# A change to a kernel

A Trainium2 kernel in raw Bass. Each change is traced through the code before it is run; then its result is given, and at the end why.

## The inputs

The reference program's inputs, by name, type and shape:

~~~text
x: float32 [64, 128, 128]
ctx_1024: float32 [64, 120, 128]
L0_xattn_Wq: float32 [128, 128]
L0_xattn_bq: float32 [128]
L0_xattn_Wk1: float32 [128, 128]
L0_xattn_bk1: float32 [128]
L0_xattn_Wk2: float32 [128, 128]
L0_xattn_bk2: float32 [128]
L0_xattn_Wv1: float32 [128, 128]
L0_xattn_bv1: float32 [128]
L0_xattn_Wv2: float32 [128, 128]
L0_xattn_bv2: float32 [128]
L0_xattn_Wo: float32 [128, 128]
L0_xattn_bo: float32 [128]
L0_xattn_g0: float32 [128]
L0_xattn_beta0: float32 [128]
L0_xattn_g1: float32 [128]
L0_xattn_beta1: float32 [128]
L0_ffn_ln_scale: float32 [128]
L0_ffn_ln_bias: float32 [128]
L0_ffn_gate_w: float32 [8, 128]
L0_ffn_Wg: float32 [8, 128, 256]
L0_ffn_Wu: float32 [8, 128, 256]
L0_ffn_Wd: float32 [8, 256, 128]
L0_ffn_sWg: float32 [128, 256]
L0_ffn_sWu: float32 [128, 256]
L0_ffn_sWd: float32 [256, 128]
L1_xattn_Wq: float32 [128, 128]
L1_xattn_bq: float32 [128]
L1_xattn_Wk: float32 [128, 128]
L1_xattn_bk: float32 [128]
L1_xattn_Wv: float32 [128, 128]
L1_xattn_bv: float32 [128]
L1_xattn_Wo: float32 [128, 128]
L1_xattn_bo: float32 [128]
L1_ffn_ln1_g: float32 [128]
L1_ffn_ln1_b: float32 [128]
L1_ffn_Wqkv: float32 [128, 384]
L1_ffn_bqkv: float32 [384]
L1_ffn_Wo: float32 [128, 128]
L1_ffn_bo: float32 [128]
L1_ffn_ln2_g: float32 [128]
L1_ffn_ln2_b: float32 [128]
L1_ffn_gate_w: float32 [128, 8]
L1_ffn_W1: float32 [8, 128, 512]
L1_ffn_b1: float32 [8, 512]
L1_ffn_W2: float32 [8, 512, 128]
L1_ffn_b2: float32 [8, 128]
L1_ffn_rW1: float32 [128, 512]
L1_ffn_rb1: float32 [512]
L1_ffn_rW2: float32 [512, 128]
L1_ffn_rb2: float32 [128]
L1_ffn_coef_w: float32 [128, 2]
L1_ffn_coef_b: float32 [2]
~~~

## The kernel

This version passes the check below. Parts that the changes do not touch are left out, as marked.

~~~python
from contextlib import ExitStack
import concourse.bass as bass
from concourse import mybir
F32 = mybir.dt.float32
BF16 = mybir.dt.bfloat16
I32 = mybir.dt.int32
ALU = mybir.AluOpType
ACT = mybir.ActivationFunctionType
AX = mybir.AxisListType
P = 128
D = 128
S2 = 120
H = 16
DH = D // H
QUAD = 32
HQ = QUAD // DH
EPS = 1e-5
E = 8
GROUP = 4
SLOT = D + 4
class Kernel:
    def __init__(self, nc, ctx, ins, out):
        self.nc, self.ctx, self.ins, self.out = nc, ctx, ins, out
        self.NB = ins["x"].shape[0]
        self.sems, self.sem_ctx = [], ExitStack()
    def sb(self, name, shape, dt=F32, ctx=None):
        return (ctx or self.ctx).enter_context(self.nc.sbuf_tensor(name, shape, dt))
    def psum(self, name, shape, ctx, dt=F32):
        return ctx.enter_context(self.nc.psum_tensor(name, shape, dt))
# ... lines 30 to 64 left out
    nc, ins, NB = k.nc, k.ins, k.NB
    k.x_res = k.sb("x_res", [P, NB, D])
    k.tmp_res = k.sb("tmp_res", [P, NB, D])
    k.vo_res = k.sb("vo_res", [P, NB, D])
    k.ident = k.sb("ident", [P, P])
    k.identb = k.sb("identb", [P, P], BF16)
# ... lines 71 to 195 left out
def build_context_attention(k):
    nc, ins, NB, w = k.nc, k.ins, k.NB, k.w
    SCALE = 1.0 / float(D) ** 0.5
    W = HQ * P
    CH = 4
    HC = H // 2
    HALF = 2 * CH
    with ExitStack() as ctx:
        sb = lambda n, s, dt=F32: k.sb(n, s, dt, ctx)
# ... lines 205 to 207 left out
        q_t = [sb(f"q_t{p}", [P, P]) for p in range(2)]
# ... lines 209 to 211 left out
        v_heads = [sb(f"v_heads{p}", [P, 2, H, QUAD]) for p in range(2)]
        probs = [sb(f"probs{p}", [P, 2, H, P]) for p in range(2)]
        maxima = sb("maxima", [P, 4, HQ], BF16)
# ... lines 215 to 218 left out
        scores = [k.psum(f"scores{i}", [P, 2, W], ctx) for i in range(2)]
# ... lines 220 to 238 left out
        def is_(b, n):
            return isinstance(b, int) and b == n
# ... lines 241 to 250 left out
        def _(pe):
# ... lines 252 to 257 left out
            def project(b, p):
                pe.wait_ge(s["xc_ready"], b + 1)
                pe.wait_ge(s["q_ready"], b)
                c_t = xc_t[p][:, P:P + S2]
                pe.matmul(qk[:, 0:P], w["L0_xattn_Wq"][:, :], xc_t[p][:, 0:P], start=True, stop=True)
                pe.matmul(qk[:, P:P + S2], w["L0_xattn_Wk1"][:, :], c_t, start=True, stop=True)
                pe.matmul(qk[:, 2 * P:2 * P + S2], w["L0_xattn_Wk2"][:, :], c_t,
                          start=True, stop=True).then_inc(s["qk_done"], 1)
# ... lines 266 to 274 left out
            def score(b, p, i):
                if i == 0:
                    pe.wait_ge(s["wide_ready"], b + 1)
                if not (is_(b, 0) and i < 4):
                    pe.wait_ge(s["probs_ready"], HALF * b + i - 3)
                q0 = QUAD * (i % 4)
                pe.matmul(bank(i), k_t[p][q0:q0 + QUAD, i // 4, :], q_wide[p][q0:q0 + QUAD, :, :],
                          start=True, stop=True).then_inc(s["scores_done"], 1)
            def shift(b, i):
                pe.wait_ge(s["max_ready"], HALF * b + i + 1)
                pe.matmul(bank(i), k.identb[0:S2, 0:S2],
                          maxima[0:S2, i % 4, :].unsqueeze(2).broadcast_to([S2, HQ, P]),
                          start=False, stop=True, skip_group_check=True).then_inc(s["shifted"], 1)
            def weigh(b, p, part):
                if part == 0:
                    pe.wait_ge(s["o_ready"], b)
                pe.wait_ge(s["v_heads_ready"], CH * b + part // 2 * 2 + 2)
                for n in (2 * part, 2 * part + 1):
                    for j in range(H // HQ):
                        h = HQ * j + n % HQ
                        mm = pe.matmul(pv[QUAD * j:QUAD * (j + 1), 0:P], v_heads[p][0:S2, n // HQ, h, :],
                                       probs[p][0:S2, n // HQ, h, :], start=(n == 0), stop=(n == 2 * HQ - 1))
                mm.then_inc(s["pv_done"] if part == 3 else s["pv_part"], 1)
# ... lines 298 to 305 left out
            def step(b, p):
                last, first = is_(b, NB - 1), is_(b, 0)
# ... lines 308 to 323 left out
            def last():
                turn_output(NB - 2)
                for part in range(4):
                    weigh(NB - 1, 1, part)
                turn_output(NB - 1)
# ... lines 329 to 335 left out
        def _(act):
# ... lines 337 to 343 left out
            def bias_qk(b, p):
                act.wait_ge(s["qk_done"], b + 1)
                if not (isinstance(b, int) and b < 2):
                    act.wait_ge(s["scores_done"], HALF * b - HALF)
                    act.wait_ge(s["v_done"], b - 1)
                    act.wait_ge(s["wide_ready"], b - 1)
# ... lines 350 to 354 left out
            def exponent(b, p, i):
                act.wait_ge(s["shifted"], HALF * b + i + 1)
                if i == 0 and not (isinstance(b, int) and b < 2):
                    act.wait_ge(s["pv_done"], b - 1)
                h0 = HQ * (i % 4)
                act.activation(probs[p][0:S2, i // 4, h0:h0 + HQ, :].rearrange("p h q -> p (h q)"), bank(i),
                               ACT.Exp, scale=SCALE).then_inc(s["probs_ready"], 1)
            def step(b, p):
                last = is_(b, NB - 1)
# ... lines 364 to 373 left out
        def _(pool):
            def spread(b, p):
                pool.wait_ge(s["q_ready"], b + 1)
                if not (isinstance(b, int) and b < 2):
                    pool.wait_ge(s["scores_done"], HALF * b - HALF)
                pool.tensor_tensor(q_wide[p][:, :, :], q_t[p][:, :].unsqueeze(1).broadcast_to([P, HQ, P]),
                                   k.headmask[:, :].unsqueeze(2).broadcast_to([P, HQ, P]),
                                   ALU.mult).then_inc(s["wide_ready"], 1)
            def scale_values(b, p, c):
                pool.wait_ge(s["rsums_ready"], CH * b + c + 1)
                if c == 0:
                    pool.wait_ge(s["v_ready"], b + 1)
                    if not (isinstance(b, int) and b < 2):
                        pool.wait_ge(s["pv_done"], b - 1)
# ... lines 388 to 399 left out
            def keep_queries(b, p):
                if not early(b):
                    pool.wait_ge(s["o_ready"], b - 1)
                pool.tensor_tensor(q_keep[p][:, :], q_t[p][:, :], k.zeros[:, 0:P], ALU.add).then_inc(s["q_kept"], 1)
            def step(b, p):
                last = is_(b, NB - 1)
# ... lines 406 to 413 left out
            for p in range(2):
                pool.memset(v_heads[p][:, :, :, :], 0.0).then_inc(s["zeroed"], 1)
            pool.wait_ge(s["zeroed"], 2)
            spread(0, 0)
            def last():
                scale_values(NB - 1, 1, 3)
                keep_queries(NB - 1, 1)
            all_sequences(pool, step, last)
        @block.vector
        def _(dve):
            def normalise(b, p):
                if not (isinstance(b, int) and b < 2):
                    dve.wait_ge(s["turned"], b - 1)
                dve.tensor_scalar(xn[p][:, :], k.x_res[:, b, :], k.mean[:, bass.ds(b, 1)], k.rstd[:, bass.ds(b, 1)],
                                  ALU.subtract, ALU.mult).then_inc(s["xn_ready"], 1)
            def bias_values(b, p):
                dve.wait_ge(s["v_done"], b + 1)
                if not (isinstance(b, int) and b < 2):
                    dve.wait_ge(s["v_heads_ready"], CH * b - CH)
# ... lines 433 to 436 left out
            def maximum(b, i):
                dve.wait_ge(s["scores_done"], HALF * b + i + 1)
                if not (is_(b, 0) and i < 4):
                    dve.wait_ge(s["shifted"], HALF * b + i - 3)
                dve.tensor_reduce(maxima[0:S2, i % 4, :], bank(i).rearrange("p (h q) -> p h q", q=P),
                                  AX.X, ALU.max, negate=True).then_inc(s["max_ready"], 1)
            def total(b, p, c):
                dve.wait_ge(s["probs_ready"], HALF * b + 2 * c + 2)
# ... lines 445 to 447 left out
                dve.wait_ge(s["sums_ready"], CH * b + c + 1)
                if not is_(b, 0):
                    dve.wait_ge(s["v_heads_ready"], CH * b + c - CH + 1)
                dve.reciprocal(rsums[0:S2, c, :], sums[0:S2, c % 2, :]).then_inc(s["rsums_ready"], 1)
            def add_queries(b, p):
                dve.wait_ge(s["pv_done"], b + 1)
                dve.wait_ge(s["o_turned"], b)
                dve.wait_ge(s["q_kept"], b + 1)
                dve.tensor_tensor(o_t[:, :], pv[:, 0:P], q_keep[p][:, :], ALU.add).then_inc(s["o_ready"], 1)
            def keep_output(b):
                dve.wait_ge(s["o_turned"], b + 1)
                dve.bn_stats(k.stats[:, b, :], vv[:, 3 * D:4 * D]).then_inc(s["stats"], 1)
                dve.tensor_copy(k.tmp_res[:, b, :], vv[:, 3 * D:4 * D]).then_inc(s["out_ready"], 1)
            def step(b, p):
                first, last = is_(b, 0), is_(b, NB - 1)
# ... lines 463 to 484 left out
            def last():
                total(NB - 1, 1, 3)
                add_queries(NB - 2, 0)
                keep_output(NB - 2)
                add_queries(NB - 1, 1)
                keep_output(NB - 1)
                dve.wait_ge(s["out_ready"], NB)
                dve.wait_ge(s["stats"], NB)
# ... lines 493 to 528 left out
def all_groups(eng, NB, step, peel=2):
# ... lines 530 to 538 left out
def build_context_output(k):
    nc, NB, w = k.nc, k.NB, k.w
    N = GROUP * D
    with ExitStack() as ctx:
        sb = lambda n, s, dt=F32: k.sb(n, s, dt, ctx)
# ... lines 544 to 549 left out
        s = {n: k.sem("o_" + n) for n in ("normed", "turned", "affine", "product", "relu", "sum", "back", "kept", "stats")}
        block = ctx.enter_context(nc.Block())
        @block.tensor
        def _(pe):
            def turn(g, p):
                pe.wait_ge(s["normed"], GROUP * (g + 1))
                if not early(g):
                    pe.wait_ge(s["affine"], g - 1)
                for n in range(GROUP):
                    mm = pe.transpose(turned[p][:, n * P:(n + 1) * P], normed[p][:, n, :], k.ident[:, :])
                mm.then_inc(s["turned"], 1)
            def multiply(g, p):
                pe.wait_ge(s["affine"], g + 1)
# ... lines 563 to 565 left out
            def turn_back(g, p):
# ... lines 567 to 570 left out
                for n in range(GROUP):
                    mm = pe.transpose(back[p][:, n * P:(n + 1) * P], r_t[p][:, n * P:(n + 1) * P], k.ident[:, :])
                mm.then_inc(s["back"], 1)
# ... lines 574 to 585 left out
        def _(act):
            def step(g, p):
# ... lines 588 to 590 left out
                act.activation(o_t[p][:, :], turned[p][:, :], ACT.Identity, bias=w["L0_xattn_beta0"][:, 0:1],
                               scale=w["L0_xattn_g0"][:, 0:1]).then_inc(s["affine"], 1)
# ... lines 593 to 609 left out
        def _(dve):
# ... lines 611 to 616 left out
            def finish(g, p):
# ... lines 618 to 620 left out
                dve.tensor_copy(group_of(k.tmp_res, g), back[p][:, :].rearrange("p (n d) -> p n d", d=D)).then_inc(s["kept"], 1)
# ... lines 622 to 626 left out
    nc, NB = k.nc, k.NB
# ... lines 628 to 666 left out
def build_prepare(k, m, columns, affine, gate_bias):
    nc, NB = k.nc, k.NB
# ... lines 669 to 671 left out
    with ExitStack() as ctx:
        sb = lambda n, s_, dt=F32: k.sb(m.name + n, s_, dt, ctx)
# ... lines 674 to 694 left out
        def _(pe):
            def logits(g, p):
# ... lines 697 to 699 left out
                for n in range(GROUP):
                    mm = pe.matmul(logit[p][:, n * n_cols:(n + 1) * n_cols], x_t[p][:, n, :], columns, start=True, stop=True)
                mm.then_inc(s["logits"], 1)
            def step(g, p):
# ... lines 704 to 706 left out
                for n in range(GROUP):
                    mm = pe.transpose(turned[p][:, n, :], xn[p][:, n, :], k.ident[:, :])
                mm.then_inc(s["turned"], 1)
# ... lines 710 to 714 left out
        def _(act):
            def step(g, p):
# ... lines 717 to 720 left out
                if affine:
                    act.activation(x_t[p][:, :, :], turned[p][:, :, :], ACT.Identity, bias=affine[1][:, 0:1],
                                   scale=affine[0][:, 0:1]).then_inc(s["copied"], 1)
                else:
                    act.activation(x_t[p][:, :, :], turned[p][:, :, :], ACT.Copy).then_inc(s["copied"], 1)
            all_groups(act, NB, step)
        if affine:
            @block.gpsimd
            def _(pool):
                def rows(t):
                    return t[:, :].unsqueeze(1).broadcast_to([P, GROUP, D])
                def step(g, p):
# ... lines 733 to 735 left out
                    pool.tensor_tensor(xa[p][:, :, :], xn[p][:, :, :], rows(affine[2]), ALU.mult).then_inc(s["scaled"], 1)
                    pool.wait_ge(s["scaled"], g + 1)
                    pool.tensor_tensor(xa[p][:, :, :], xa[p][:, :, :], rows(affine[3]), ALU.add).then_inc(s["moved"], 1)
                all_groups(pool, NB, step)
        @block.vector
        def _(dve):
            def keep(g, p):
                dve.wait_ge(s["copied"], g + 1)
                dve.tensor_scalar(group_of(k.tmp_res, g), x_t[p][:, :, :], 1.0, None, ALU.mult).then_inc(s["kept"], 1)
# ... lines 745 to 767 left out
def build_route(k, m, logit_bias):
    nc, NB, NT = k.nc, k.NB, m.tiles(k.NB)
    with ExitStack() as ctx:
        sb = lambda n, s_, dt=F32: k.sb(m.name + n, s_, dt, ctx)
        t0, t1, probs, counts = (sb(n, [P, NB, E]) for n in ("rt0", "rt1", "rprobs", "rcounts"))
        chosen = [sb(f"rchosen{j}", [P, NB, E]) for j in range(2)]
        both = sb("rboth", [P, NB, E], BF16)
# ... lines 775 to 784 left out
        ready, exp_done, counted = (k.sem(m.name + "r_" + n) for n in ("shifted", "exp_done", "counted"))
# ... lines 786 to 793 left out
        def _(act):
            act.wait_ge(ready, 1)
            act.activation(probs[:, :, :], t0[:, :, :], ACT.Exp).then_inc(exp_done, 1)
            if n_exp == 2:
                act.wait_ge(ready, 2)
                act.activation(k.coef[:, :, :], k.coef[:, :, :], ACT.Exp).then_inc(exp_done, 1)
# ... lines 800 to 805 left out
        def _(dve):
# ... lines 807 to 816 left out
            if n_exp == 2:
                C = k.logits[:, :, E:E + 2]
                do(dve.tensor_reduce(v[1][:, :], C, AX.X, ALU.max))
                TT(k.coef[:, :, :], C, v[1][:, :].unsqueeze(2).broadcast_to([P, NB, 2]), ALU.subtract).then_inc(ready, 1)
# ... lines 821 to 853 left out
            a, b_, shift = counts, t0, 1
            while shift < NB:
                dve.tensor_copy(b_[:, 0:shift, :], a[:, 0:shift, :]).then_inc(link.sem, 1)
# ... lines 857 to 863 left out
            ea, eb, shift = small[0], small[1], 1
            while shift < E:
                dve.tensor_copy(eb[:, 0:shift], ea[:, 0:shift]).then_inc(link.sem, 1)
# ... lines 867 to 885 left out
def build_dispatch(k, m, s_up, s_down, shared_bias=None):
    nc, NB = k.nc, k.NB
    RING = 4
    N = GROUP * P
    UP = s_up.shape[1] // P
    C = m.chunks
    with ExitStack() as ctx:
        sb = lambda n, s_, dt=F32: k.sb(m.name + n, s_, dt, ctx)
# ... lines 894 to 937 left out
        def _(pe):
# ... lines 939 to 943 left out
            def go_down(g_, p):
# ... lines 945 to 947 left out
                for n in range(GROUP):
                    for c in range(C):
                        mm = pe.matmul(result[p][:, n * D:(n + 1) * D], h_t[p][c][:, n * P:(n + 1) * P], s_down[:, c, :],
                                       start=(c == 0), stop=(c == C - 1))
                mm.then_inc(s["result"], 1)
# ... lines 953 to 1017 left out
def build_experts(k, m, up, down, up_bias=None, down_bias=None):
# ... lines 1019 to 1022 left out
    with ExitStack() as ctx:
        sb = lambda n, s_, dt=F32: k.sb(m.name + n, s_, dt, ctx)
# ... lines 1025 to 1043 left out
        def each(eng, step):
            for r in range(R):
                step(0, r)
            with eng.Fori(1, NR - 1) as n:
                for r in range(R):
                    step(n, r)
            for r in range(R):
                step(NR - 1, r)
# ... lines 1052 to 1093 left out
        def _(pe):
            def expert(at):
                return pe.value_load(k.slot_expert[0:1, bass.ds(slot(at), 1)], min_val=0, max_val=E - 1)
            def turn_x(at):
                n, r = at
                if r % QD == 0:
                    pe.wait_ge(loaded[r // QD], 16 * n + 16)
                if back2(at):
                    pe.wait_ge(s["x_ready"], slot(at) - 1)
                pe.transpose(turned[r % 2][:, 0:P], x_in[r // QD][:, r % QD, 0:D], k.ident[:, :]).then_inc(s["turned"], 1)
# ... lines 1104 to 1110 left out
            def turn_h(at):
# ... lines 1112 to 1115 left out
                for c in range(C):
                    mm = pe.transpose(h_turned[p][:, c * P:(c + 1) * P], h[p][:, c * P:(c + 1) * P], k.ident[:, :])
                mm.then_inc(s["h_turned"], 1)
            def go_down(at):
# ... lines 1120 to 1124 left out
                for c in range(C):
                    mm = pe.matmul(result[p][:, 0:D], h_t[p][:, c * P:(c + 1) * P], down[:, e, c, :],
                                   start=(c == 0), stop=(c == C - 1))
                mm.then_inc(s["result"], 1)
            def step(n, r):
                for d, work in ((1, turn_x), (0, go_up), (-1, turn_h), (-2, go_down)):
# ... lines 1131 to 1133 left out
            turn_x((0, 0))
            each(pe, step)
# ... lines 1136 to 1139 left out
        def _(act):
            def copy_x(at):
# ... lines 1142 to 1145 left out
                act.activation(x_t[p][:, :], turned[p][:, 0:P], ACT.Copy).then_inc(s["x_ready"], 1)
# ... lines 1147 to 1164 left out
            each(act, step)
        @block.vector
        def _(dve):
# ... lines 1168 to 1189 left out
            def close(at):
                n, r = at
                p, q = r % 2, r // QD
                e = expert(at) if down_bias is not None else None
                dve.wait_ge(s["result"], slot(at) + 1)
                if r % QD == 0 and not early(n, 1):
                    dve.wait_ge(stored[q], 16 * QD * n)
                if down_bias is not None:
                    op = dve.tensor_tensor(y[q][:, r % QD, :], result[p][:, 0:D], down_bias[:, e, :], ALU.add)
                else:
                    op = dve.tensor_copy(y[q][:, r % QD, :], result[p][:, 0:D])
                op.then_inc(s["y_ready"], 1)
            def step(n, r):
                for d, work in ((-1, copy_h), (0, open_), (-2, close)):
# ... lines 1204 to 1206 left out
            each(dve, step)
            copy_h((NR - 1, R - 1))
            close((NR - 1, R - 2))
            close((NR - 1, R - 1))
def build_combine(k, m, stats=True):
    nc, NB = k.nc, k.NB
    with ExitStack() as ctx:
# ... lines 1214 to 1216 left out
        s = {n: k.sem(m.name + "c_" + n) for n in ("first", "second", "stats")}
        taken = s["second" if m.top == 2 else "first"]
        block = ctx.enter_context(nc.Block())
        NG = NB // GROUP
        def each(eng, step):
            for r in range(RING):
                step(r, r, 0)
            with eng.Fori(1, NG // RING) as i:
                for r in range(RING):
                    step(RING * i + r, r, i)
        @block.sync
        def _(sp):
            def step(g, r, i):
                if not early(g, RING):
                    sp.wait_ge(taken, GROUP * (g - RING + 1))
                for j in range(m.top):
                    first = m.results_row(NB, j)
                    sp.dma_start(rows[r][j][:, :, :],
                                 k.results[bass.ds(g * (GROUP * P) + first, GROUP * P), :].rearrange("(n t) d -> t n d", t=P)
                                 ).then_inc(loaded[r], 16)
            each(sp, step)
        @block.vector
        def _(dve):
            def step(g, r, i):
                dve.wait_ge(loaded[r], 16 * m.top * i + 16 * m.top)
                for j in range(m.top):
                    done = s["first"] if j == 0 else s["second"]
# ... lines 1244 to 1253 left out
            each(dve, step)
            if stats:
                dve.wait_ge(s["stats"], NB)
def build_expert_layer_0(k):
    nc, ins = k.nc, k.ins
    m = Experts("m0_", 256, 2, 2, ACT.Silu)
    with ExitStack() as ctx:
# ... lines 1261 to 1265 left out
        scale = k.sb("m0_scale", [P, 1], F32, ctx)
# ... lines 1267 to 1273 left out
        loads = [(up[:, :, 0:256], ins["L0_ffn_Wg"].rearrange("e h i -> h e i")),
# ... lines 1275 to 1279 left out
                 (scale[:, :], column(ins["L0_ffn_ln_scale"])), (bias[:, :], column(ins["L0_ffn_ln_bias"]))]
        with ExitStack() as inner:
            ps = k.psum("m0_bias_ps", [P, 512], inner)
# ... lines 1283 to 1288 left out
            def _(dve):
                dve.wait_ge(loaded, 16 * len(loads))
                link(dve, dve.tensor_scalar(gate_scaled[:, :], gate[:, :], scale[:, 0:1], None, ALU.mult))
                link(dve, dve.tensor_copy(bias_wide[:, :], bias[:, 0:1].broadcast_to([P, P])))
# ... lines 1293 to 1305 left out
def build_correlation(k):
    nc, ins, NB = k.nc, k.ins, k.NB
    N = GROUP * P
    with ExitStack() as ctx:
        sb = lambda n, s_, dt=F32: k.sb(n, s_, dt, ctx)
# ... lines 1311 to 1317 left out
        xf = [sb(f"c_xf{p}", [P, N]) for p in range(2)]
# ... lines 1319 to 1327 left out
        x_spec, c_spec = k.psum("c_x_spec", [P, N], ctx), k.psum("c_c_spec", [P, N], ctx)
        q_spec, k_spec = k.psum("c_q_spec", [P, N], ctx), k.psum("c_k_spec", [P, N], ctx)
        power = k.psum("c_power", [P, 512], ctx)
        back = k.psum("c_back", [P, 512], ctx)
# ... lines 1332 to 1334 left out
        s = {n: k.sem("c_" + n) for n in ("ones_set", "normed", "x_spec", "c_spec", "xf", "cf", "q_spec", "k_spec", "kf",
                                          "product", "power", "spectrum", "corr", "shifted", "exp_done", "weighted", "turned", "turn_copied", "flipped", "twice", "stored")}
        loads = [(wq[:, :], ins["L1_xattn_Wq"]), (wk[:, :], ins["L1_xattn_Wk"]), (bq[:, :], ins["L1_xattn_bq"].unsqueeze(0)),
                 (bk[:, :], ins["L1_xattn_bk"].unsqueeze(0)), (dft[:, :], ins["c_dft"]), (inverse[:, :], ins["c_inverse"]),
                 (flip[:, :], ins["c_flip"]), (dft_sums[:, :, :], ins["c_dft_sums"].unsqueeze(0))]
# ... lines 1340 to 1354 left out
        def _(pe):
            def spectra(g, p):
                pe.wait_ge(s["normed"], GROUP * (g + 1))
                pe.wait_ge(s["xf"], g)
                for n in range(GROUP):
                    mm = pe.matmul(x_spec[:, n * P:(n + 1) * P], xn[p][:, n, :], dft[:, :], start=True, stop=True)
                mm.then_inc(s["x_spec"], 1)
                pe.wait_ge(cx_loaded[p], 8 * (g - p) + 16)
                pe.wait_ge(s["cf"], g)
                for n in range(GROUP):
                    mm = pe.matmul(c_spec[:, n * P:(n + 1) * P], cx[p][0:S2, n, :], dft[0:S2, :], start=True, stop=True)
                mm.then_inc(s["c_spec"], 1)
            def project(g, p):
                pe.wait_ge(s["cf"], g + 1)
                pe.wait_ge(s["kf"], g)
                pe.matmul(k_spec[:, :], wk[:, :], cf[p][:, :], start=True, stop=False)
                pe.matmul(k_spec[:, :], bk[:, :], dft_sums[:, 1, :].unsqueeze(1).broadcast_to([1, GROUP, P]),
                          start=False, stop=True).then_inc(s["k_spec"], 1)
                pe.wait_ge(s["xf"], g + 1)
                pe.wait_ge(s["product"], g)
                pe.matmul(q_spec[:, :], wq[:, :], xf[p][:, :], start=True, stop=False)
                pe.matmul(q_spec[:, :], bq[:, :], dft_sums[:, 0, :].unsqueeze(1).broadcast_to([1, GROUP, P]),
                          start=False, stop=True).then_inc(s["q_spec"], 1)
            def powers(g, p):
                pe.wait_ge(s["product"], g + 1)
                for n in range(GROUP):
                    mm = pe.matmul(power[:, bass.ds(GROUP * g + n, 1)], product[p][:, n, :], ones[:, :], start=True, stop=True)
                mm.then_inc(s["power"], 1)
            def step(g, p):
# ... lines 1384 to 1386 left out
                project(g, p)
# ... lines 1388 to 1394 left out
            pe.transpose(power[:, 0:NB], weight[:, :], k.ident[0:NB, 0:NB]).then_inc(s["turned"], 1)
# ... lines 1396 to 1398 left out
        def _(act):
            def step(g, p):
# ... lines 1401 to 1403 left out
                act.activation(xf[p][:, :], x_spec[:, :], ACT.Copy).then_inc(s["xf"], 1)
# ... lines 1405 to 1407 left out
                act.activation(kf[p][:, :], k_spec[:, :], ACT.Copy).then_inc(s["kf"], 1)
            all_groups(act, NB, step)
            act.wait_ge(s["shifted"], 1)
            act.activation(work[:, :], corr[:, :], ACT.Exp).then_inc(s["exp_done"], 1)
        @block.vector
        def _(dve):
# ... lines 1414 to 1446 left out
            dve.tensor_scalar(corr[:, :], corr[:, :], best[:, 0:1], None, ALU.subtract).then_inc(s["shifted"], 1)
# ... lines 1448 to 1456 left out
def build_roll(k):
    nc, ins, NB = k.nc, k.ins, k.NB
    N = GROUP * P
    with ExitStack() as ctx:
        roll = [k.sb(f"v_roll{p}", [P, GROUP, P], F32, ctx) for p in range(2)]
        bo_rows = k.sb("v_bo", [P, D], F32, ctx)
        rolled = [k.psum(f"v_rolled{p}", [P, N], ctx) for p in range(2)]
# ... lines 1464 to 1479 left out
        def _(pe):
            def step(g, p):
# ... lines 1482 to 1484 left out
                for n in range(GROUP):
                    mm = pe.matmul(rolled[p][:, n * D:(n + 1) * D], roll[p][0:S2, n, :], k.vo_res[0:S2, GROUP * g + n, :],
                                   start=True, stop=True)
                mm.then_inc(s["rolled"], 1)
            all_groups(pe, NB, step)
        @block.gpsimd
        def _(pool):
            def step(g, p):
                pool.tensor_tensor(group_of(k.x_res, g), group_of(k.x_res, g),
                                   bo_rows[:, :].unsqueeze(1).broadcast_to([P, GROUP, D]), ALU.add).then_inc(s["added"], 1)
# ... lines 1495 to 1503 left out
                dve.wait_ge(s["biased"], g + 1)
                for n in range(GROUP):
                    dve.bn_stats(k.stats[:, GROUP * g + n, :], k.x_res[:, GROUP * g + n, :]).then_inc(s["stats"], 1)
            all_groups(dve, NB, step)
            dve.wait_ge(s["stats"], NB)
def build_self_attention(k):
# ... lines 1510 to 1517 stand in the diff
        wqkv, wo = sb("s_wqkv", [P, 3 * D]), sb("s_wo", [P, D])
        gain, shift_ = sb("s_gain", [P, 1]), sb("s_shift", [P, 1])
        bq, bk = sb("s_bq", [P, 1]), sb("s_bk", [P, 1])
        bv_rows, bo_rows = sb("s_bv_rows", [P, D]), sb("s_bo_rows", [P, D])
        rstd12 = sb("s_rstd12", [P, NB])
        xn = [sb(f"s_xn{p}", [P, D]) for p in range(2)]
        xf = sb("s_xf", [P, D])
        xn_t = [sb(f"s_xn_t{p}", [P, P]) for p in range(2)]
        q_t = [sb(f"s_q_t{p}", [P, P]) for p in range(2)]
# ... lines 1527 to 1548 stand in the diff
        loads = [(wqkv[:, :], ins[P_ + "Wqkv"]), (wo[:, :], ins[P_ + "Wo"]), (gain[:, :], column(ins[P_ + "ln1_g"])),
                 (shift_[:, :], column(ins[P_ + "ln1_b"])), (bq[:, :], column(ins[P_ + "bqkv"][0:D])),
                 (bk[:, :], column(ins[P_ + "bqkv"][D:2 * D])), (bv_rows[:, :], row_broadcast(ins[P_ + "bqkv"][2 * D:3 * D], P)),
                 (bo_rows[:, :], row_broadcast(ins[P_ + "bo"], P))]
        block = ctx.enter_context(nc.Block())
        def each(eng, step, last):
            for b in (0, 1):
                step(b, b)
            with eng.Fori(1, NB // 2 - 1) as i:
                for p in (0, 1):
                    step(2 * i + p, p)
            for b in (NB - 2, NB - 1):
                step(b, b % 2)
# ... lines 1562 to 1569 stand in the diff
                sp.dma_start(to, of).then_inc(loaded, 16)
        @block.tensor
        def _(pe):
            def turn_x(b, p):
                pe.wait_ge(s["xn_ready"], b + 1)
                pe.wait_ge(s["v_ready"], b)
                pe.transpose(front[:, 3 * P:4 * P], xn[p][:, :], k.ident[:, :]).then_inc(s["turned"], 1)
            def project(b, p):
                pe.wait_ge(s["xn_t_ready"], b + 1)
# ... lines 1579 to 1654 stand in the diff
                output(NB - 1)
            pe.wait_ge(loaded, 16 * len(loads))
# ... lines 1657 to 1662 stand in the diff
            def affine(b, p):
                act.wait_ge(s["turned"], b + 1)
                if not early(b):
                    act.wait_ge(s["qkv_done"], b - 1)
                act.activation(xn_t[p][:, :], front[:, 3 * P:4 * P], ACT.Identity, bias=shift_[:, 0:1],
                               scale=gain[:, 0:1]).then_inc(s["xn_t_ready"], 1)
            def bias_qk(b, p):
                act.wait_ge(s["qkv_done"], b + 1)
                if not early(b):
                    act.wait_ge(s["scores_done"], CH * (b - 1))
# ... lines 1673 to 1712 stand in the diff
                pool.wait_ge(s["qk_ready"], b + 1)
                if not early(b):
                    pool.wait_ge(s["scores_done"], CH * (b - 1))
                pool.tensor_tensor(k_wide[p][:, :, :], k_t[p][:, :].unsqueeze(1).broadcast_to([P, HQ, P]),
                                   k.headmask[:, :].unsqueeze(2).broadcast_to([P, HQ, P]), ALU.mult).then_inc(s["wide_ready"], 1)
            def grow(b):
                pool.wait_ge(s["x2_ready"], b + 1)
                pool.tensor_tensor(k.x_res[:, b, :], k.x_res[:, b, :], k.tmp_res[:, b, :], ALU.add).then_inc(s["grown"], 1)
            def step(b, p):
                if not is_(b, NB - 1):
                    spread(b + 1, 1 - p)
                if not is_(b, 0):
                    grow(b - 1)
            for p in range(2):
                pool.memset(v_heads[p][:, :, :], 0.0).then_inc(s["zeroed"], 1)
            pool.wait_ge(s["zeroed"], 2)
            for p in range(2):
                first = v_heads[p][:, :, :]
                pool.memset(bass.AP(tensor=first.tensor, offset=first.offset + QUAD,
                                    ap=[list(first.ap[0]), [HQ * COL, H // HQ], [COL + 1, HQ]]), 1.0).then_inc(s["ones_set"], 1)
            pool.wait_ge(s["ones_set"], 2)
            spread(0, 0)
            each(pool, step, lambda: grow(NB - 1))
            pool.wait_ge(s["grown"], NB)
        @block.vector
        def _(dve):
            def normalise(b, p):
                if not early(b):
                    dve.wait_ge(s["turned"], b - 1)
                dve.tensor_scalar(xn[p][:, :], k.x_res[:, b, :], k.mean[:, bass.ds(b, 1)], rstd12[:, bass.ds(b, 1)],
                                  ALU.subtract, ALU.mult).then_inc(s["xn_ready"], 1)
            def bias_v(b, p):
                dve.wait_ge(s["qk_ready"], b + 1)
                if not early(b):
                    dve.wait_ge(s["pv_done"], b - 1)
                first = v_heads[p][:, :, :]
                blocks = bass.AP(tensor=first.tensor, offset=first.offset,
# ... lines 1750 to 1766 stand in the diff
                dve.tensor_copy(o_t[:, :], out_ps[:, 0:2 * P]).then_inc(s["o_ready"], 1)
            def mix(b):
                dve.wait_ge(s["o_turned"], b + 1)
                both = out_ps[:, 2 * P:4 * P].rearrange("p (j c) -> p j c", c=COL)
                dve.reciprocal(rsum[:, :].rearrange("p (j h) -> p j h", h=HQ), both[:, :, QUAD:QUAD + HQ]).then_inc(s["recip"], 1)
                dve.wait_ge(s["recip"], b + 1)
                dve.wait_ge(s["mixed_turned"], b)
                dve.tensor_tensor(mixed[:, :].rearrange("p (j h d) -> p j h d", h=HQ, d=DH),
                                  both[:, :, 0:QUAD].rearrange("p j (h d) -> p j h d", d=DH),
                                  rsum[:, :].rearrange("p (j h) -> p j h", h=HQ).unsqueeze(3).broadcast_to([P, H // HQ, HQ, DH]),
                                  ALU.mult).then_inc(s["mixed"], 1)
            def base(b):
                dve.tensor_scalar(xf[:, :], k.x_res[:, b, :], k.mean[:, bass.ds(b, 1)], k.rstd[:, bass.ds(b, 1)],
                                  ALU.subtract, ALU.mult).then_inc(s["xf_ready"], 1)
                dve.wait_ge(s["xf_ready"], b + 1)
                dve.tensor_tensor(xf[:, :], xf[:, :], bo_rows[:, :], ALU.add).then_inc(s["x2_biased"], 1)
# ... lines 1783 to 1812 stand in the diff
                close(NB - 1)
                dve.wait_ge(s["stats"], NB)
            link(dve, dve.tensor_tensor(rstd12[:, :], k.rstd[:, :], k.rstd2[:, :], ALU.mult))
            dve.wait_ge(loaded, 16 * len(loads))
            dve.wait_ge(s["ones_set"], 2)
            normalise(0, 0)
# ... lines 1819 to 1824 stand in the diff
    m = Experts("m1_", 512, 4, 1, ACT.Gelu)
    N_ = "L1_ffn_"
    with ExitStack() as ctx:
        sb = lambda n, s_, dt=F32: k.sb("m1_" + n, s_, dt, ctx)
        columns = sb("columns", [P, E + 2])
        gain, shift_, gain_rows, shift_rows = sb("gain", [P, 1]), sb("shift", [P, 1]), sb("gain_rows", [P, D]), sb("shift_rows", [P, D])
# ... lines 1831 to 1864 left out
    nc, NB = k.nc, k.NB
# ... lines 1866 to 1873 left out
def build(nc, ins, out):
    with ExitStack() as ctx:
# ... lines 1876 to 1891 left out
        k.sem_ctx.close()
def kernel(**inputs):
# ... lines 1894 to 1901 left out
    arrays["in_c_headmask"] = ((rows[:, None] % QUAD) // DH == np.arange(HQ)).astype(np.float32)
    NB = inputs["x"].shape[0]
# ... lines 1904 to 1923 left out
~~~

## The check

Each version is built for the chip and then run in the instruction-level simulator with its race detector on. The run must end, and the outputs must be finite and agree with the reference within bounds. A version can fail by a data race, a semaphore race, a deadlock, NaN or inf, wrong values, a read of memory that it has not written, or a refusal by the build. The simulator fills memory that was never written with NaN and refuses most reads of bytes that still belong to an earlier tile. The race detector takes semaphore waits and drains, with what follows from them, as order. Queue order serves between TensorE's matmuls and transposes, except in the row-tile case below; on another engine it does not order a compute instruction's write after an earlier compute instruction's read, whatever the distance. It also counts as data races, when nothing orders them, two engines on one PSUM bank and 32-partition quadrant, reads included; two matmuls from different row tiles of one tiling mode into one bank and quadrant; and two Pool instructions in which different Q7 cores both read or both write the same 16 partitions, the cores being counted from each operand's start partition. A wait on an engine's compute instruction covers its earlier compute instructions. Most reads of SBUF or PSUM bytes last written under another tensor's name are refused, padding included.

## Change 1, to the kernel above

~~~diff
--- before.py
+++ after.py
@@ -1510,8 +1510,7 @@
     nc, ins, NB = k.nc, k.ins, k.NB
     SCALE = 1.0 / float(DH) ** 0.5
     W = HQ * P
-    CH = 2
-    HC = H // 2
+    CH = H // HQ
     COL = 2 * QUAD
     with ExitStack() as ctx:
         sb = lambda n, s_, dt=F32: k.sb(n, s_, dt, ctx)
@@ -1527,22 +1526,22 @@
         k_t = [sb(f"s_k_t{p}", [P, P]) for p in range(2)]
         k_wide = [sb(f"s_k_wide{p}", [P, HQ, P]) for p in range(2)]
         v_heads = [sb(f"s_v_heads{p}", [P, H, COL]) for p in range(2)]
-        maxima = [sb(f"s_maxima{c}", [P, HC], BF16) for c in range(2)]
-        probs = [sb(f"s_probs{c}", [P, HC, P]) for c in range(2)]
-        probs_t = [sb(f"s_probs_t{c}", [P, HC, P]) for c in range(2)]
+        maxima = [sb(f"s_maxima{i}", [P, HQ], BF16) for i in range(CH)]
+        probs = [sb(f"s_probs{i}", [P, W]) for i in range(CH)]
+        probs_t = [sb(f"s_probs_t{i}", [P, W]) for i in range(CH)]
         o_t = sb("s_o_t", [P, 2 * P])
         rsum = sb("s_rsum", [P, H])
         mixed = sb("s_mixed", [P, D])
         mixed_t = sb("s_mixed_t", [P, P])
-        scores = [k.psum(f"s_scores{c}", [P, 2, W], ctx) for c in range(2)]
-        p_turned = k.psum("s_p_turned", [P, 2, W], ctx)
+        scores = [k.psum(f"s_scores{i}", [P, W], ctx) for i in range(CH)]
+        p_turned = [k.psum(f"s_p_turned{j}", [P, W], ctx) for j in range(2)]
         front = k.psum("s_front", [P, 512], ctx)
         out_ps = k.psum("s_out", [P, 512], ctx)
         loaded = k.sem("s_loaded")
         link = Chain(k.sem("s_chain"))
         s = {n: k.sem("s_" + n) for n in
              ("zeroed", "ones_set", "xn_ready", "xf_ready", "turned", "xn_t_ready", "qkv_done", "qk_ready", "v_ready", "wide_ready",
-              "scores_done", "max_ready", "shifted", "probs_ready", "p_turned", "p_copied_a", "p_copied_b", "pv_part", "pv_done",
+              "scores_done", "max_ready", "shifted", "probs_ready", "p_turned", "p_copied_even", "p_copied_odd", "pv_part", "pv_done",
               "o_ready", "o_turned", "recip", "mixed", "mixed_turned", "mixed_t_ready", "projected", "x2_ready",
               "x2_biased", "stats", "grown")}
         P_ = "L1_ffn_"
@@ -1562,8 +1561,6 @@
             last()
         def is_(b, n):
             return isinstance(b, int) and b == n
-        def before(b, c):
-            return (b, c - 1) if c else None if is_(b, 0) else (b - 1, CH - 1)
         @block.sync
         def _(sp):
             for to, of in loads:
@@ -1579,76 +1576,80 @@
                 pe.matmul(front[:, 0:P], wqkv[:, 0:D], xn_t[p][:, :], start=True, stop=True)
                 pe.matmul(front[:, P:2 * P], wqkv[:, D:2 * D], xn_t[p][:, :], start=True, stop=True)
                 pe.matmul(front[:, 2 * P:3 * P], xn_t[p][:, :], wqkv[:, 2 * D:3 * D], start=True, stop=True).then_inc(s["qkv_done"], 1)
-            def score(b, p, c):
-                pe.wait_ge(s["wide_ready"], b + 1)
+            def score(b, p, i):
+                if i == 0:
+                    pe.wait_ge(s["wide_ready"], b + 1)
                 if not is_(b, 0):
-                    pe.wait_ge(s["probs_ready"], CH * (b - 1) + c + 1)
-                for j in range(2):
-                    q0 = QUAD * (2 * c + j)
-                    mm = pe.matmul(scores[c][:, j, :], q_t[p][q0:q0 + QUAD, :], k_wide[p][q0:q0 + QUAD, :, :], start=True, stop=True)
-                mm.then_inc(s["scores_done"], 1)
-            def shift(b, c):
-                pe.wait_ge(s["max_ready"], CH * b + c + 1)
-                for j in range(2):
-                    mm = pe.matmul(scores[c][:, j, :], k.identb[:, :],
-                                   maxima[c][:, HQ * j:HQ * (j + 1)].unsqueeze(2).broadcast_to([P, HQ, P]),
-                                   start=False, stop=True, skip_group_check=True)
-                mm.then_inc(s["shifted"], 1)
-            def turn_p(b, c):
-                pe.wait_ge(s["probs_ready"], CH * b + c + 1)
-                pe.wait_ge(s["p_copied_a"], CH * b + c)
-                pe.wait_ge(s["p_copied_b"], CH * b + c)
-                for h in range(HC):
-                    mm = pe.transpose(p_turned[:, h // HQ, h % HQ * P:(h % HQ + 1) * P], probs[c][:, h, :], k.ident[:, :])
+                    pe.wait_ge(s["probs_ready"], CH * (b - 1) + i + 1)
+                q0 = QUAD * i
+                pe.matmul(scores[i][:, :], q_t[p][q0:q0 + QUAD, :], k_wide[p][q0:q0 + QUAD, :, :],
+                          start=True, stop=True).then_inc(s["scores_done"], 1)
+            def shift(b, i):
+                pe.wait_ge(s["max_ready"], CH * b + i + 1)
+                pe.matmul(scores[i][:, :], k.identb[:, :], maxima[i][:, :].unsqueeze(2).broadcast_to([P, HQ, P]),
+                          start=False, stop=True, skip_group_check=True).then_inc(s["shifted"], 1)
+            def turn_p(b, i):
+                pe.wait_ge(s["probs_ready"], CH * b + i + 1)
+                pe.wait_ge(s["p_copied_odd" if i % 2 else "p_copied_even"], 2 * b + i // 2)
+                for h in range(HQ):
+                    mm = pe.transpose(p_turned[i % 2][:, h * P:(h + 1) * P], probs[i][:, h * P:(h + 1) * P], k.ident[:, :])
                 mm.then_inc(s["p_turned"], 1)
             def weigh(b, p, c):
-                pe.wait_ge(s["p_copied_a"], CH * b + c + 1)
-                pe.wait_ge(s["p_copied_b"], CH * b + c + 1)
+                pe.wait_ge(s["p_copied_even"], 2 * b + c + 1)
+                pe.wait_ge(s["p_copied_odd"], 2 * b + c + 1)
                 if c == 0:
                     pe.wait_ge(s["v_ready"], b + 1)
-                    pe.wait_ge(s["x2_ready"], b)
+                    pe.wait_ge(s["o_ready"], b)
                 for h in range(HQ):
                     for half in range(2):
                         mm = pe.matmul(out_ps[COL * half:COL * (half + 1), c * P:(c + 1) * P],
-                                       v_heads[p][:, HQ * (2 * c + half) + h, :], probs_t[c][:, HQ * half + h, :],
+                                       v_heads[p][:, HQ * (2 * c + half) + h, :], probs_t[2 * c + half][:, h * P:(h + 1) * P],
                                        start=(h == 0), stop=(h == HQ - 1))
                 mm.then_inc(s["pv_done"] if c else s["pv_part"], 1)
             def turn_o(b):
                 pe.wait_ge(s["o_ready"], b + 1)
+                pe.wait_ge(s["x2_ready"], b)
                 for jj in range(2):
                     mm = pe.transpose(out_ps[:, (2 + jj) * P:(3 + jj) * P], o_t[:, jj * P:(jj + 1) * P], k.ident[:, :])
                 mm.then_inc(s["o_turned"], 1)
             def turn_mixed(b):
                 pe.wait_ge(s["mixed"], b + 1)
-                pe.transpose(out_ps[:, 0:P], mixed[:, :], k.ident[:, :]).then_inc(s["mixed_turned"], 1)
+                pe.transpose(out_ps[:, 2 * P:3 * P], mixed[:, :], k.ident[:, :]).then_inc(s["mixed_turned"], 1)
             def output(b):
                 pe.wait_ge(s["mixed_t_ready"], b + 1)
-                pe.matmul(out_ps[:, P:2 * P], mixed_t[:, :], wo[:, :], start=True, stop=True).then_inc(s["projected"], 1)
+                pe.matmul(out_ps[:, 3 * P:4 * P], mixed_t[:, :], wo[:, :], start=True, stop=True).then_inc(s["projected"], 1)
             def step(b, p):
                 last, first = is_(b, NB - 1), is_(b, 0)
-                score(b, p, 1)
+                score(b, p, 2)
+                shift(b, 0)
                 if not first:
-                    turn_p(b - 1, 1)
-                shift(b, 0)
+                    turn_p(b - 1, 3)
                 if not last:
-                    turn_x(b + 1, 1 - p)
+                    project(b + 1, 1 - p)
+                score(b, p, 3)
+                shift(b, 1)
+                turn_p(b, 0)
                 if not first:
                     weigh(b - 1, 1 - p, 1)
                 if not last:
-                    project(b + 1, 1 - p)
-                turn_p(b, 0)
+                    score(b + 1, 1 - p, 0)
+                shift(b, 2)
+                turn_p(b, 1)
                 if not first:
                     turn_o(b - 1)
-                shift(b, 1)
+                if not last:
+                    score(b + 1, 1 - p, 1)
                 if not first:
                     turn_mixed(b - 1)
-                if not last:
-                    score(b + 1, 1 - p, 0)
+                shift(b, 3)
+                turn_p(b, 2)
+                if not (last or is_(b, NB - 2)):
+                    turn_x(b + 2, p)
+                weigh(b, p, 0)
                 if not first:
                     output(b - 1)
-                weigh(b, p, 0)
             def last():
-                turn_p(NB - 1, 1)
+                turn_p(NB - 1, 3)
                 weigh(NB - 1, 1, 1)
                 turn_o(NB - 1)
                 turn_mixed(NB - 1)
@@ -1657,6 +1658,8 @@
             turn_x(0, 0)
             project(0, 0)
             score(0, 0, 0)
+            score(0, 0, 1)
+            turn_x(1, 1)
             each(pe, step, last)
         @block.scalar
         def _(act):
@@ -1673,40 +1676,39 @@
                     act.wait_ge(s["wide_ready"], b - 1)
                 act.activation(q_t[p][:, :], front[:, 0:P], ACT.Identity, bias=bq[:, 0:1])
                 act.activation(k_t[p][:, :], front[:, P:2 * P], ACT.Identity, bias=bk[:, 0:1]).then_inc(s["qk_ready"], 1)
-            def exponent(b, c):
-                act.wait_ge(s["shifted"], CH * b + c + 1)
+            def exponent(b, i):
+                act.wait_ge(s["shifted"], CH * b + i + 1)
                 if not is_(b, 0):
-                    act.wait_ge(s["p_turned"], CH * (b - 1) + c + 1)
-                act.activation(probs[c][:, :, :].rearrange("p h k -> p (h k)"),
-                               scores[c][:, :, :].rearrange("p j k -> p (j k)"), ACT.Exp, scale=SCALE).then_inc(s["probs_ready"], 1)
-            def copy_p(b, c):
-                act.wait_ge(s["p_turned"], CH * b + c + 1)
+                    act.wait_ge(s["p_turned"], CH * (b - 1) + i + 1)
+                act.activation(probs[i][:, :], scores[i][:, :], ACT.Exp, scale=SCALE).then_inc(s["probs_ready"], 1)
+            def copy_p(b, i):
+                act.wait_ge(s["p_turned"], CH * b + i + 1)
                 if not is_(b, 0):
-                    act.wait_ge(s["pv_done"] if c else s["pv_part"], b)
-                act.activation(probs_t[c][:, 0:HQ, :].rearrange("p h k -> p (h k)"), p_turned[:, 0, :], ACT.Copy).then_inc(s["p_copied_a"], 1)
+                    act.wait_ge(s["pv_done"] if i // 2 else s["pv_part"], b)
+                act.activation(probs_t[i][:, :], p_turned[0][:, :], ACT.Copy).then_inc(s["p_copied_even"], 1)
             def copy_mixed(b):
                 act.wait_ge(s["mixed_turned"], b + 1)
                 act.wait_ge(s["projected"], b)
-                act.activation(mixed_t[:, :], out_ps[:, 0:P], ACT.Copy).then_inc(s["mixed_t_ready"], 1)
+                act.activation(mixed_t[:, :], out_ps[:, 2 * P:3 * P], ACT.Copy).then_inc(s["mixed_t_ready"], 1)
             def step(b, p):
                 last, first = is_(b, NB - 1), is_(b, 0)
-                if not first:
-                    copy_p(b - 1, 1)
                 exponent(b, 0)
                 if not last:
-                    affine(b + 1, 1 - p)
                     bias_qk(b + 1, 1 - p)
+                exponent(b, 1)
                 copy_p(b, 0)
-                exponent(b, 1)
+                exponent(b, 2)
                 if not first:
                     copy_mixed(b - 1)
-            def last():
-                copy_p(NB - 1, 1)
-                copy_mixed(NB - 1)
+                exponent(b, 3)
+                copy_p(b, 2)
+                if not (last or is_(b, NB - 2)):
+                    affine(b + 2, p)
             act.wait_ge(loaded, 16 * len(loads))
             affine(0, 0)
             bias_qk(0, 0)
-            each(act, step, last)
+            affine(1, 1)
+            each(act, step, lambda: copy_mixed(NB - 1))
         @block.gpsimd
         def _(pool):
             def spread(b, p):
@@ -1750,17 +1752,17 @@
                                  ap=[list(first.ap[0]), [HQ * COL, H // HQ], [COL + DH, HQ], [1, DH]])
                 dve.tensor_tensor(blocks, front[:, 2 * P:3 * P].rearrange("p (j h d) -> p j h d", h=HQ, d=DH),
                                   bv_rows[:, :].rearrange("p (j h d) -> p j h d", h=HQ, d=DH), ALU.add).then_inc(s["v_ready"], 1)
-            def maximum(b, c):
-                dve.wait_ge(s["scores_done"], CH * b + c + 1)
+            def maximum(b, i):
+                dve.wait_ge(s["scores_done"], CH * b + i + 1)
                 if not is_(b, 0):
-                    dve.wait_ge(s["shifted"], CH * (b - 1) + c + 1)
-                dve.tensor_reduce(maxima[c][:, :], scores[c][:, :, :].rearrange("p j (h q) -> p (j h) q", q=P),
+                    dve.wait_ge(s["shifted"], CH * (b - 1) + i + 1)
+                dve.tensor_reduce(maxima[i][:, :], scores[i][:, :].rearrange("p (h q) -> p h q", q=P),
                                   AX.X, ALU.max, negate=True).then_inc(s["max_ready"], 1)
-            def copy_p(b, c):
-                dve.wait_ge(s["p_turned"], CH * b + c + 1)
+            def copy_p(b, i):
+                dve.wait_ge(s["p_turned"], CH * b + i + 1)
                 if not is_(b, 0):
-                    dve.wait_ge(s["pv_done"] if c else s["pv_part"], b)
-                dve.tensor_copy(probs_t[c][:, HQ:HC, :].rearrange("p h k -> p (h k)"), p_turned[:, 1, :]).then_inc(s["p_copied_b"], 1)
+                    dve.wait_ge(s["pv_done"] if i // 2 else s["pv_part"], b)
+                dve.tensor_copy(probs_t[i][:, :], p_turned[1][:, :]).then_inc(s["p_copied_odd"], 1)
             def copy_o(b):
                 dve.wait_ge(s["pv_done"], b + 1)
                 dve.wait_ge(s["o_turned"], b)
@@ -1783,30 +1785,35 @@
             def close(b):
                 dve.wait_ge(s["projected"], b + 1)
                 dve.wait_ge(s["x2_biased"], b + 1)
-                dve.tensor_tensor(k.tmp_res[:, b, :], out_ps[:, P:2 * P], xf[:, :], ALU.add).then_inc(s["x2_ready"], 1)
+                dve.tensor_tensor(k.tmp_res[:, b, :], out_ps[:, 3 * P:4 * P], xf[:, :], ALU.add).then_inc(s["x2_ready"], 1)
                 dve.wait_ge(s["x2_ready"], b + 1)
                 dve.bn_stats(k.stats[:, b, :], k.tmp_res[:, b, :]).then_inc(s["stats"], 1)
             def step(b, p):
                 last, first = is_(b, NB - 1), is_(b, 0)
+                maximum(b, 2)
                 if not first:
-                    copy_p(b - 1, 1)
-                maximum(b, 1)
-                if not first:
-                    copy_o(b - 1)
+                    copy_p(b - 1, 3)
+                if not (first or is_(b, 1)):
+                    base(b - 2)
+                    close(b - 2)
+                maximum(b, 3)
                 if not last:
                     bias_v(b + 1, 1 - p)
                 if not first:
+                    copy_o(b - 1)
+                if not (last or is_(b, NB - 2)):
+                    normalise(b + 2, p)
+                if not last:
+                    maximum(b + 1, 0)
+                copy_p(b, 1)
+                if not first:
                     mix(b - 1)
-                    base(b - 1)
-                copy_p(b, 0)
-                if not first:
-                    close(b - 1)
                 if not last:
-                    if not is_(b, NB - 2):
-                        normalise(b + 2, p)
-                    maximum(b + 1, 0)
+                    maximum(b + 1, 1)
             def last():
-                copy_p(NB - 1, 1)
+                copy_p(NB - 1, 3)
+                base(NB - 2)
+                close(NB - 2)
                 copy_o(NB - 1)
                 mix(NB - 1)
                 base(NB - 1)
@@ -1819,6 +1826,7 @@
             bias_v(0, 0)
             normalise(1, 1)
             maximum(0, 0)
+            maximum(0, 1)
             each(dve, step, last)
 def build_expert_layer_1(k):
     nc, ins, NB = k.nc, k.ins, k.NB
~~~

### Trace

1. The diff, hunk by hunk.
 - Constants: `CH` goes from 2 to `H // HQ` = 4, and `HC` is dropped.
 - Buffers: `maxima`, `probs` and `probs_t` become four tiles each. `scores` becomes four one-bank tensors, and `p_turned` becomes two. `p_copied_a/b` become `p_copied_even/odd`.
 - `before` is dropped.
 - PE: `score`, `shift` and `turn_p` work per chunk of four heads. `weigh` waits for `o_ready` instead of `x2_ready`, and the `x2_ready` wait moves to `turn_o`. `turn_mixed` and `output` move to columns 2P:3P and 3P:4P of `out_ps`. The step order is new, with `weigh(b, p, 0)` ahead of `output(b - 1)`.
 - PE prologue: adds `score(0, 0, 1)` and `turn_x(1, 1)`.
 - ACT: four `exponent` calls, `copy_p` for even chunks, `copy_mixed` from the new columns, `affine` two sequences ahead.
 - DVE: `maximum` per chunk, `copy_p` for odd chunks, `base`/`close` delayed to `b - 2`, a new prologue `maximum(0, 1)`.

2. Space and names. DH = 8, HQ = 4 and W = 512 fp32, which is 2 KiB, one bank. Scores take 4 banks, `p_turned` 2, `front` 1 and `out_ps` 1, so 8 of 8, as before. SBUF totals stay the same: four [P, 512] tiles replace two [P, 8, 128] tiles. Every printed use of `HC` is replaced.

3. Do the counts with CH = 4 agree? The PE issues scores (0,0), (0,1), (0,2), (0,3), (1,0), (1,1), ..., so `scores_done` for (b, i) is 4b+i+1, as `maximum` expects. DVE maxima follow the same order. `p_turned` runs (0,0) to (0,3), then (1,0). `p_copied_even` is raised by ACT alone: 2b+1 after (b,0) and 2b+2 after (b,2). `p_copied_odd` is raised by DVE alone. `turn_p` waits for `2 * b + i // 2`; for (1,2) that is 3, meaning `copy_p(1,0)`, the last reader of that bank. Each semaphore has one incrementing engine, so no semaphore race shows here.

4. Score banks. `score(b, p, i)` overwrites bank i after `probs_ready >= 4(b-1)+i+1`, so exp of the previous sequence has read it. `shift` waits for `max_ready`, so DVE has read it. Row tile 32i always meets its own bank, so two row tiles never share one. `shift` adds over the whole bank that `score` opened with `start=True`, so its bits are set. This closes.

5. `front`. `turn_x(b+2)` waits `v_ready >= b+2`, so `bias_v(b+1)` is done, and that in turn waited `qk_ready`, so ACT is done reading as well. `project` waits `xn_t_ready`, so `affine` is done reading. This closes.

6. Is there a deadlock in the first trips?
 - Prologue: `turn_x(1,1)` needs `v_ready` 1 and `xn_ready` 2, and the DVE prologue gives both before it needs a score.
 - Step 0: `score(1,·,0)` needs `wide_ready` 2, which follows from `bias_qk(1)` after `project(1)`. `turn_p(0,2)` needs even >= 1 and `probs_ready` 3; ACT does `copy_p(0,0)` and then `exponent(0,2)`, and `shift(0,2)` is already issued. `weigh(0,0)` needs odd >= 1; DVE reaches `copy_p(0,1)` after `maximum(1,0)`, whose score was issued earlier.
 - Step 1: `weigh(0,·,1)` needs `copy_p(0,3)`, which follows `maximum(1,2)`. `turn_o(0)` needs `copy_o(0)`. `turn_mixed(0)` needs `mix(0)`, which comes after `maximum(2,0)` (`scores_done` 9, issued before `turn_o(0)`) and after `copy_p(1,1)` (`p_turned` 6, also issued before). No cycle appears up to here.

7. `out_ps` is one bank used by three engines. The PSUM page of the Trainium skill says that a TensorE write and a ScalarE or VectorE access to one bank and quadrant collide even at disjoint columns. Hence every reader must be ordered against every PE write to the bank, not only writes to its own columns.
 The readers are `copy_o`, `mix` and `close` on DVE and `copy_mixed` on ACT. The writers are `weigh`, `turn_o`, `turn_mixed` and `output`.

8. Is `copy_mixed(0)` ordered against `weigh(1, 1, 0)`?
 - PE in step 1, after `turn_mixed(0)` (`mixed_turned` = 1): `shift(1,3)` waits `max_ready >= 8`. `turn_p(1,2)` waits `probs_ready >= 7` and even >= 3. `turn_x(3,1)` waits `xn_ready >= 4` and `v_ready >= 3`. `weigh(1,1,0)` waits even >= 3, odd >= 3, `v_ready >= 2` and `o_ready >= 1`. Only afterwards does `output(0)` wait `mixed_t_ready >= 1`.
 - ACT in step 1: `exponent(1,0)`, `bias_qk(2)`, `exponent(1,1)`, `copy_p(1,0)` (even = 3), `exponent(1,2)` (`probs_ready` = 7), then `copy_mixed(0)`, then `exponent(1,3)` (`probs_ready` = 8).
 - Every ACT count the PE asks for (even 3, `probs_ready` 7) is raised before `copy_mixed(0)`.
 - Could DVE carry the order? `max_ready` 8 is `maximum(1,3)`, odd 3 is `copy_p(1,1)`, `v_ready` 3 is `bias_v(2)` and `xn_ready` 4 is `normalise(3)`. All precede `mix(0)` in DVE's step 1, and none waits on `mixed_t_ready`.
 - In the other direction, `copy_mixed(0)` waits only `mixed_turned >= 1` and `projected >= 0`, both met before `weigh(1,1,0)`.
 - `weigh` writes `out_ps[0:64]` and `out_ps[64:128]`, all four quadrants. `copy_mixed` reads `out_ps[:, 2 * P:3 * P]` on all partitions. The two are unordered: a bank conflict.
 In the old code `weigh(b, p, 0)` stood after `output(b - 1)`, which waits `mixed_t_ready`, and it also waited `x2_ready`. The change removes both.

9. `close(b-2)` against `weigh(b-1, ·, 1)`. In step 2 DVE runs `maximum(2,2)`, `copy_p(1,3)`, `base(0)`, `close(0)`. PE `weigh(1,1,1)` waits odd >= 4, which `copy_p(1,3)` raises before `close(0)`; `x2_ready` is waited only later, in `turn_o(1)`. The waits in between, `xn_t_ready`, even >= 4, `max_ready` 10 and `probs_ready` 9, come from earlier work. `close(0)` reads the bank that `weigh(1,1,1)` writes, again unordered.

10. The remaining uses. `turn_o` comes after `copy_o` by `o_ready` and after `close(b-1)` by `x2_ready >= b`; `turn_mixed` comes after `mix`; `output` comes after `copy_mixed`. These close. The accumulation groups in the bank do not interleave on the PE, so values on their own would stand.

11. Forecast: space, counts and the first trips hold, so the kernel should build and run into step 1. There `weigh(1,1,0)` and `copy_mixed(0)` meet on the `out_ps` bank with no wait between them, on every schedule as far as order goes. Step 2 adds a second pair, `close(0)` with `weigh(1,1,1)`. A data race by PSUM bank conflict is expected first.

Verdict before the run: it fails with a data race (chance of passing: 3 in 100).

### Result

The version failed with a data race.

~~~text
PsumBankConflict: PSUM bank conflict (core 0): Activation READ(s_out) and the earlier PE WRITE(s_out) both use PSUM bank 7, partitions 0-31, and nothing orders them: the earlier instruction is PE instruction #5338 and engine Activation is only synchronized with PE instructions through #5329.
Prior Instruction I-7587 :  PE Matmult out=[dt.float32@s_out_set:[[512, 64], [1, 128]]] in=[dt.float32@s_probs_t0_set+128:[[512, 128], [1, 128]], dt.float32@s_v_heads1_set+64:[[1024, 128], [1, 64]]] start_tensor_calc=False stop_tensor_calc=False tile_size=(128, 64) tile_position=(0, 0) 
Current Instruction I-8024 : ACT Activation wait:S[s_projected]>=0 out=[dt.float32@s_mixed_t_set:[[128, 128], [1, 128]]] in=[dt.float32@s_out_set+256:[[512, 128], [1, 128]], 0, 1, 0] func=ActivationFunctionType.Copy  update:S[s_mixed_t_ready]++1
~~~

## Trying a fix

Step 8 found this: Activation READ(s_out) is `copy_mixed`, PE #5338 belongs to a part-0 `weigh` (`v_heads1`, `probs_t0`), and synchronization reaches only #5329. `weigh` needs `mixed_t_ready` for part 0 and, for step 9's `close` pair, `x2_ready` for part 1.

~~~diff
--- before.py
+++ after.py
@@ -1598,4 +1598,5 @@
                 pe.wait_ge(s["p_copied_even"], 2 * b + c + 1)
                 pe.wait_ge(s["p_copied_odd"], 2 * b + c + 1)
+                pe.wait_ge(s["x2_ready" if c else "mixed_t_ready"], b)
                 if c == 0:
                     pe.wait_ge(s["v_ready"], b + 1)
~~~

`weigh(b, p, 0)` now follows `copy_mixed(b - 1)`, and `weigh(b, p, 1)` follows `close(b - 1)`. Both producers depend only on PE work issued earlier: `turn_mixed(b - 1)` and `output(b - 1)`. The last sequence keeps that order, so no cycle appears. At b = 0 both counts are zero. No buffer or increment changes. The remaining risk is a different race, hidden by the first or resting on a left-out line. Chance of passing: 90 in 100.

The patched version passed the check.

The run confirms that the patched version passes the whole check; it was not run on a chip. Real waits cure the fault, and the new step order, column moves and four-chunk split stay. What is given up is the overlap of `weigh` with `copy_mixed` and `close`, which the bank forbids. The patch makes one older wait redundant: `x2_ready` in `turn_o`. The `o_ready` wait in `weigh` was redundant before the patch, because `turn_o(b - 1)`, earlier on the PE, waits for the same count. The `x2_ready` half was not tested alone.

## Why change 1 failed

The rule is per bank and quadrant, not per column: the check states it, as does the PSUM page of the Trainium skill. Before the change, `weigh(b, p, 0)` followed `output(b - 1)`, which waits for `mixed_t_ready`, and its own `x2_ready` wait ordered it after `close(b - 1)`.

A run on a chip could give wrong results if the two overlap: that page reports `PSUM_COLLISION` and wrong data for colliding readers. This kernel on a chip: not run.

The trace in hindsight. Step 8 decided it, naming the exact pair and every count that fails to order it.

One false remark, in step 10: "The accumulation groups in the bank do not interleave on the PE". In `weigh`, `half` is the inner loop, so the groups of `out_ps` partitions 0:64 and 64:128 alternate. They sit in different quadrants, which the PSUM page calls independent, so the conclusion on values is unharmed.

Step 9's second pair, `close(0)` with `weigh(1,1,1)`, recounts correctly (odd >= 4 comes before `close(0)`), but the message does not report it. The patched version closes it too, because `weigh` waits for `x2_ready` >= b when `c` is 1.

To carry over. When a change moves a matmul ahead of another that waited for a reader in the same PSUM bank, check that waits still order the moved matmul, in one direction or the other, against every ScalarE and VectorE read or write of that bank and quadrant, even at disjoint columns.
